# A change to a kernel

A Trainium2 kernel in raw Bass. Each change is traced through the code before it is run; then its result is given, and at the end why.

## The inputs

From the reference program:

~~~python
kernel_name = 'mk_decoder_preln_d4_seqx_r8_8d0b15'
~~~

The reference program's inputs, by name, type and shape:

~~~text
x: float32 [4, 256, 256]
ctx_1024: float32 [4, 256, 128]
fside_BxSx2_0: float32 [4, 256, 2]
L0_attn_W_qkv: float32 [768, 256]
L0_attn_W_out: float32 [256, 256]
L0_xattn_in_proj_w: float32 [256, 128]
L0_xattn_conv_w: float32 [256, 4]
L0_xattn_conv_b: float32 [256]
L0_xattn_x_proj_w: float32 [40, 256]
L0_xattn_dt_proj_w: float32 [256, 8]
L0_xattn_dt_proj_b: float32 [256]
L0_xattn_A_log: float32 [256, 16]
L0_xattn_D: float32 [256]
L0_ffn_gate_w: float32 [16, 256]
L0_ffn_w_gate: float32 [16, 176, 256]
L0_ffn_w_up: float32 [16, 176, 256]
L0_ffn_w_down: float32 [16, 256, 176]
L1_attn_wq: float32 [256, 256]
L1_attn_wk: float32 [256, 256]
L1_attn_wv: float32 [256, 256]
L1_attn_wo: float32 [256, 256]
L1_xattn_in_proj_w: float32 [256, 128]
L1_xattn_conv_w: float32 [256, 1, 4]
L1_xattn_conv_b: float32 [256]
L1_xattn_x_proj_w: float32 [40, 256]
L1_xattn_dt_proj_w: float32 [256, 8]
L1_xattn_dt_proj_b: float32 [256]
L1_xattn_A_log: float32 [256, 16]
L1_xattn_D: float32 [256]
L1_ffn_gate_w: float32 [1024, 256]
L1_ffn_up_w: float32 [1024, 256]
L1_ffn_down_w: float32 [256, 1024]
L2_attn_Wq: float32 [256, 256]
L2_attn_bq: float32 [256]
L2_attn_Wk: float32 [128, 256]
L2_attn_bk: float32 [128]
L2_attn_Wv: float32 [128, 256]
L2_attn_bv: float32 [128]
L2_attn_Wo: float32 [256, 256]
L2_attn_bo: float32 [256]
L2_attn_rand_matrix: float32 [8, 16]
L2_xattn_Wq: float32 [128, 128]
L2_xattn_bq: float32 [128]
L2_xattn_Wk: float32 [128, 128]
L2_xattn_bk: float32 [128]
L2_ffn_gate_w: float32 [8, 256]
L2_ffn_w_gate: float32 [8, 256, 176]
L2_ffn_w_up: float32 [8, 256, 176]
L2_ffn_w_down: float32 [8, 176, 256]
L2_ffn_sw_gate: float32 [256, 704]
L2_ffn_sw_up: float32 [256, 704]
L2_ffn_sw_down: float32 [704, 256]
L2_ffn_shared_gate_w: float32 [256, 1]
L3_attn_W_in: float32 [256, 256]
L3_attn_b_in: float32 [256]
L3_attn_W_decay: float32 [256, 256]
L3_attn_b_decay: float32 [256]
L3_attn_W_gate: float32 [256, 256]
L3_attn_b_gate: float32 [256]
L3_attn_W_out: float32 [256, 256]
L3_attn_b_out: float32 [256]
L3_attn_decay_bias: float32 [256]
L3_xattn_Wq: float32 [256, 256]
L3_xattn_Wkv: float32 [128, 512]
L3_xattn_Wout: float32 [256, 256]
L3_xattn_bout: float32 [256]
L3_ffn_gate_weight: float32 [64, 256]
L3_ffn_gate_up_proj: float32 [64, 192, 256]
L3_ffn_down_proj: float32 [64, 256, 96]
~~~

## The kernel

This version passes the check below. Parts that the changes do not touch are left out, as marked.

~~~python
from contextlib import ExitStack
import numpy as np
import concourse.bass as bass
from concourse import mybir
F32 = mybir.dt.float32
I32 = mybir.dt.int32
U32 = mybir.dt.uint32
BF16 = mybir.dt.bfloat16
F16 = mybir.dt.float16
ALU = mybir.AluOpType
ACT = mybir.ActivationFunctionType
AX_X = mybir.AxisListType.X
P = 128
B, S, D = 4, 256, 256
CTX = 128
T = B * S
# ... lines 17 to 19 left out
PAIR = 1024
NORMS = 12
EPS = 1e-5
TWO_PI = 2.0 * np.pi
SIN_SCALE = float(np.float32(TWO_PI * (1 - 2e-7)))
ROUND = 1.5 * 2.0 ** 23
N_STATE, D_CONV, DT_RANK = 16, 4, 8
# ... lines 27 to 29 left out
class Order:
# ... lines 31 to 35 left out
    def wait(self, eng):
        eng.wait_ge(self.sem, self.made if self.turn is None else self.turn + self.made)
    def link(self, eng, ins):
        self.mark(ins)
        self.wait(eng)
class Machine:
    def __init__(self, nc, ctx, dram):
# ... lines 43 to 51 left out
        self.psum = ctx.enter_context(nc.psum_tensor("psum", [P, 4 * PAIR], F32))
# ... lines 53 to 64 left out
    def sb(self, name, shape, dt=F32):
        return self.ctx.enter_context(self.nc.sbuf_tensor(name, shape, dt))
    def sem(self, name):
        if self.stage_sems is None:
            return self.ctx.enter_context(self.nc.semaphore(name))
        self.stage_sems += 1
        assert self.stage_sems <= STAGE_SEMS
        return self.ctx.enter_context(self.nc.semaphore(name, num=self.first_stage_sem + self.stage_sems - 1))
    def pair(self, i, rows=P):
        return self.psum[0:rows, i * PAIR:(i + 1) * PAIR]
# ... lines 75 to 86 left out
    def load_weights(self, eng, groups):
        for group in groups:
            for name in self.w_loaded[group][2]:
                eng.dma_start(self.w[name][:], self.dram[name]).then_inc(self.w_loaded[group][0], 16)
    def wait_weights(self, eng, group):
        eng.wait_ge(self.w_loaded[group][0], self.w_loaded[group][1])
def norm_vector(m, dve, n):
# ... lines 94 to 98 left out
        ins = nc.vector.bn_aggr(m.moments[:, t, :], m.stats[:, t, :])
    ins.then_inc(m.moments_ready, 1)
    dve.wait_ge(m.rstd_ready, n + 1)
    for t in range(TILES):
        nc.vector.tensor_scalar(m.h[:, t, :], m.resid[:, t, :], m.moments[:, t, 0:1], m.rstd[:, 1, t:t + 1],
                                ALU.subtract, ALU.mult).then_inc(m.h_ready, 1)
# ... lines 105 to 109 left out
def norm_tensor(m, pe, n):
    nc = m.nc
    for t in range(TILES):
        pe.wait_ge(m.h_ready, TILES * n + t + 1)
        for k in range(KD):
            at = k * PAIR + t * P
            ins = nc.tensor.transpose(m.psum[:, at:at + P], m.h[:, t, k * P:(k + 1) * P], m.ident[:])
# ... lines 117 to 125 left out
def wait_hT(m, eng, j, half=1):
    eng.wait_ge(m.hT_ready, 4 * j + 2 * (half + 1))
class Jobs:
# ... lines 129 to 138 left out
    def wait_room(self, eng, name):
        i = self.at(name) - 4
        if i >= 0:
            k = self.takers[i]
            eng.wait_ge(self.emptied[k], self.takers[:i + 1].count(k))
    def wait_filled(self, eng, name):
        eng.wait_ge(self.filled, self.at(name) + 1)
# ... lines 146 to 169 left out
def add_tokens(m, dve, jobs, names, scale=1.0, bias=None):
    nc = m.nc
    if bias is not None:
        m.dve_order.link(dve, nc.vector.tensor_tensor(m.resid[:], m.resid[:],
                                                      bias.unsqueeze(1).to_broadcast([P, TILES, D]), ALU.add))
# ... lines 175 to 251 left out
def state_space(m, layer, n):
# ... lines 253 to 270 left out
    SLOTS = 4
# ... lines 272 to 281 left out
    GROUPS = N_STATE // SLOTS
    with nc.Block(name=g + "block") as block:
        @block.sync
        def _(sp):
# ... lines 286 to 291 left out
            with sp.Fori(1, GROUPS) as i:
# ... lines 293 to 297 left out
        def _(pool):
# ... lines 299 to 318 left out
            with pool.Fori(0, GROUPS) as i:
                group(i, i * (SLOTS * KD))
        @block.tensor
        def _(pe):
# ... lines 323 to 344 left out
            def add(c, rhs, start, stop):
                for half in range(2):
                    cols = slice(half * HALF, (half + 1) * HALF)
                    ins = nc.tensor.matmul(m.pair(2 + c)[:, cols], lhsT=m.ident[:], rhs=rhs[:, cols], start=start,
# ... lines 349 to 352 left out
            def group(q0, last):
                for s in range(SLOTS):
                    for c in range(KD):
                        pe.wait_ge(read_ready, q0 + s * KD + c + 1 + KD)
                        add(c, read[c], False, last and s == SLOTS - 1).then_inc(summed, 1)
            with pe.Fori(0, GROUPS - 1) as i:
                group(i * (SLOTS * KD), False)
            group((GROUPS - 1) * SLOTS * KD, True)
            pe.wait_ge(product, KD)
            for q in range(2):
                for b in range(2 * q, 2 * q + 2):
                    for lh in range(2):
                        for c in range(KD):
                            at = q * PAIR + (2 * (b % 2) + lh) * D + c * P
                            src = conv[:, c, b * S + lh * P:b * S + (lh + 1) * P]
                            ins = nc.tensor.transpose(m.psum[:, at:at + P], src, m.ident[:])
                ins.then_inc(turned, 1)
        @block.scalar
        def _(act):
# ... lines 372 to 399 left out
            with act.Fori(0, GROUPS) as i:
# ... lines 401 to 407 left out
        def _(dve):
            o = m.dve_order
            dve.sem_inc(scanned, KD)
            dve.sem_inc(read_ready, KD)
# ... lines 412 to 436 left out
            dve.sem_inc(summed, KD)
            with dve.Fori(0, GROUPS) as i:
# ... lines 439 to 464 left out
    times(p, 2.0, relu, ALU.mult, ALU.add, out=delta).then_inc(delta_ready, 1)
ROUTED_BY = 9
GROUP = 4
BACKS = 3 * TILES
def by_steps(eng, groups, step, lag):
    for s in range(GROUP):
        step(0, s, True, False)
    with eng.Fori(1, groups) as i:
        for s in range(GROUP):
            step(i * GROUP, s, False, False)
    for s in range(lag):
        step(groups * GROUP, s, False, True)
def experts(m, n, j, tag, routed, top, rows, chunks, ahead, shared=0, normalize=False, floor=None):
    nc = m.nc
    E = routed
    R = routed + (1 if shared else 0)
    K = top
    F = rows * chunks
    PAD = 8 - top
    BLOCKS = -(-((K * T + E * (P - 1)) // P) // GROUP) * GROUP
    GROUPS = BLOCKS // GROUP
    FEWEST = K * T // P // GROUP
    GONE = -2.0
    sb, sem = m.sb, lambda s: m.sem(tag + s)
    router, iota, token = m.w[tag + "router"], m.w["iota"], m.w["token"]
    ring = lambda name, shape, count, dt=F32: [sb(tag + f"{name}{i}", shape, dt) for i in range(count)]
    combine = sb(tag + "combine", [P, TILES, E])
    probs = sb(tag + "probs", [P, TILES, routed + PAD])
    rest = sb(tag + "rest", [P, TILES, routed + PAD])
    best = sb(tag + "best", [P, TILES, 8])
    row = sb(tag + "row", [P, TILES])
    goes = sb(tag + "goes", [P, TILES, E])
    before = sb(tag + "before", [P, TILES + 1, E])
    number = sb(tag + "number", [P, TILES, E])
    slots = sb(tag + "slots", [P, TILES, E])
    picked = [sb(tag + f"picked{i}", [P, TILES, E]) for i in range(2)]
    over = sb(tag + "over", [P, E, TILES])
    blocks, ends, starts = (sb(tag + s, [P, E]) for s in ("blocks", "ends", "starts"))
# ... lines 503 to 515 stand in the diff
    lane_hot = ring("lane_hot", [P, P, TILES], 2, F16)
    block_hot = ring("block_hot", [P, BLOCKS, TILES], 2, F16)
    token_of = sb(tag + "token_of", [P, BLOCKS + 2], U32)
    token_now = ring("token_now", [P, 2], 2, U32)
    open_gate = sb(tag + "open_gate", [P, TILES]) if shared else None
    shared_y = ring("shared_y", [P, D], 2) if shared else None
    up = ring("up", [P, F], 2) if shared else None
    x = ring("x", [P, D], GROUP)
    xT = ring("xT", [P, KD, P], 2)
    w_in = sb(tag + "w_in", [P, ahead, KD, 2 * F])
    w_down = sb(tag + "w_down", [rows, ahead, chunks, D])
    place = lambda b: b & (ahead - 1)
    shared_place = lambda e: ahead - shared + e
    silu = ring("silu", [P, F], 2)
    gated = ring("gated", [P, F], 2)
    gatedT = ring("gatedT", [rows, chunks, P], 2)
    y = ring("y", [P, D], GROUP)
    hT_rows = m.hT[:].rearrange("p k (t d) -> p (k t) d", d=D)
    back = [b[:] for b in ring("back", [P, D], TILES)] + [b[:, t, :] for b in (m.h, hT_rows) for t in range(TILES)]
    h_rows = nc.dram_tensor(tag + "h_rows", (T, D), F32).ap()
    y_rows = nc.dram_tensor(tag + "y_rows", (BLOCKS * P, D), F32).ap()
    y_groups = y_rows.rearrange("(g b p) d -> g b p d", b=GROUP, p=P)
    bank = lambda i: m.psum[:, i * 512:(i + 1) * 512]
    logits = bank(4)[:, 0:TILES * R].rearrange("p (t e) -> p t e", e=R)
    rank = bank(5)[:, 0:TILES * E]
# ... lines 541 to 546 stand in the diff
    y_ps = [bank(i)[:, 0:D] for i in (6, 7)]
# ... lines 548 to 558 stand in the diff
    UNITS = shared * TILES
    if shared:
        assert shared == GROUP
        s_in_ps = [bank(i)[:, 0:2 * F] for i in (0, 1)]
        s_gT_ps = bank(2)[0:rows, 0:chunks * P].rearrange("p (c t) -> p c t", t=P)
        s_y_ps = [bank(i)[:, 0:D] for i in (3, 7)]
        s_in, s_silu, s_gate, s_turned, s_gT, s_down, s_weighed, s_added = (
            sem(s) for s in ("s_in", "s_silu", "s_gate", "s_turned", "s_gT", "s_down", "s_weighed", "s_added"))
    EARLIER = 16 if shared else 0
    def source(name, e):
        return m.dram[tag + name][bass.ds(e, 1)].rearrange("o p x -> (o p) x")
    def shared_tensor(pe, u):
        if u < UNITS:
            t, e = divmod(u, shared)
            if t == 0:
                pe.wait_ge(in_loaded[e], 16)
            if u >= 2:
                pe.wait_ge(s_silu, u - 1)
            for k in range(KD):
                ins = nc.tensor.matmul(s_in_ps[u % 2], lhsT=m.hT[:, k, t * P:(t + 1) * P], rhs=w_in[:, shared_place(e), k, :],
                                       start=(k == 0), stop=(k == KD - 1))
            ins.then_inc(s_in, 1)
        if 1 <= u <= UNITS:
# ... lines 582 to 585 left out
            for c in range(chunks):
                ins = nc.tensor.transpose(s_gT_ps[:, c, :], gated[v % 2][:, c * rows:(c + 1) * rows], m.ident[:])
# ... lines 588 to 609 left out
                act.wait_ge(s_turned, u)
                if u >= 3:
                    act.wait_ge(s_down, u - 2)
                nc.scalar.activation(gatedT[(u - 1) % 2][:], s_gT_ps, ACT.Copy).then_inc(s_gT, 1)
            if u >= shared and u % shared == 2:
                t = u // shared - 1
                act.wait_ge(s_down, (t + 1) * shared)
                if t >= 2:
                    act.wait_ge(s_added, t - 1)
                nc.scalar.activation(shared_y[t % 2][:], s_y_ps[t % 2], ACT.Copy,
                                     scale=open_gate[:, t:t + 1]).then_inc(s_weighed, 1)
    def shared_gpsimd(pool):
        def add(t):
            pool.wait_ge(s_weighed, t + 1)
            nc.gpsimd.tensor_tensor(m.resid[:, t, :], shared_y[t % 2][:], m.resid[:, t, :], ALU.add).then_inc(s_added, 1)
        for u in range(UNITS):
            pool.wait_ge(s_silu, u + 1)
            if u >= 2:
                pool.wait_ge(s_turned, u - 1)
            nc.gpsimd.tensor_tensor(gated[u % 2][:], silu[u % 2][:], up[u % 2][:], ALU.mult).then_inc(s_gate, 1)
# ... lines 630 to 640 stand in the diff
            for e in range(shared):
                at = shared_place(e)
                sp.dma_start(w_in[:, at, :, :].rearrange("p c x -> p (c x)"), source("w_in", routed + e)).then_inc(in_loaded[e], 16)
                sp.dma_start(w_down[:, at, :, :].rearrange("p c x -> p (c x)"), source("w_down", routed + e)).then_inc(
                    down_loaded[e], 16)
            sp.wait_ge(m.h_ready, TILES * (n + 1))
            sp.dma_start(h_rows.rearrange("(t p) d -> p t d", p=P), m.h[:]).then_inc(h_stored, 16)
            with sp.Fori(FEWEST, GROUPS) as i:
                sp.dma_start(y_groups[bass.ds(i, 1)].rearrange("o b p d -> p (o b) d"),
                             m.h[:, 0:GROUP, :]).then_inc(filled, 16)
            groups = group_count(sp)
            def step(base, s, first, last):
                e = sp.value_load(owners[0:1, bass.ds(base + s, 1)], min_val=0, max_val=E - 1)
                for w, name, used, loaded in ((w_in, "w_in", in_done, in_loaded), (w_down, "w_down", down_done, down_loaded)):
                    if first and shared and base + s >= ahead - shared:
                        sp.wait_ge(s_in if w is w_in else s_down, UNITS - shared + s + 1)
                    if not first:
                        sp.wait_ge(used, base + (s - ahead + 1))
                        sp.sem_inc(may_load, 1)
                    if not first or base or shared:
                        sp.wait_ge(loaded[s], base * (16 // GROUP) + (16 if shared else 0))
                    sp.sem_inc(may_load, 1)
                    sp.dma_start(w[:, bass.ds(place(base + s), 1), :, :].rearrange("p o c x -> p (o c x)"), source(name, e)).then_inc(
                        loaded[s], 16)
            for g in range(ahead // GROUP):
                for s in range(GROUP):
                    step(g * GROUP, s, True, False)
            with sp.Fori(ahead // GROUP, groups) as i:
                for s in range(GROUP):
                    step(i * GROUP, s, False, False)
        @block.gpsimd
        def _(pool):
# ... lines 673 to 676 left out
            groups = group_count(pool)
# ... lines 678 to 680 left out
            def next_tokens(i, s, first):
                half = (s + 1) // 2 % 2
                if half == 0 or not first:
                    for k in range(2):
                        pool.wait_ge(x_loaded[2 * half + k], i * 16 + (16 if half == 0 else 0))
                        pool.sem_inc(may_gather, 1)
                nc.gpsimd.tensor_copy(token_now[half][:], token_of[:, bass.ds(i * GROUP + s + 1, 2)]).then_inc(token_ready, 1)
            def gather(i, s, first):
                pool.wait_ge(token_ready, i * 2 + (1 + (s + 1) // 2 if s % 2 == 0 else (s + 1) // 2))
                pool.sem_inc(may_gather, 1)
                if not first:
                    pool.wait_ge(x_turned, i * GROUP + (s - GROUP + 1))
                    pool.sem_inc(may_gather, 1)
                nc.gpsimd.indirect_dma_start(
                    x[s][:], None, h_rows, bass.IndirectOffsetOnAxis(ap=token_now[s // 2][:, s % 2:s % 2 + 1], axis=0)).then_inc(
                        x_loaded[s], 16)
                if s % 2:
                    next_tokens(i, s, first)
            for s in range(GROUP):
                gather(0, s, True)
# ... lines 701 to 710 stand in the diff
                    if q >= BACKS:
                        pool.wait_ge(accumulated, q - BACKS + 1)
                    nc.gpsimd.indirect_dma_start(
                        back[q % BACKS], None, y_rows, bass.IndirectOffsetOnAxis(ap=slot_index[:, c, t:t + 1], axis=0)).then_inc(
                            back_loaded[q % BACKS], 16)
        @block.tensor
        def _(pe):
            norm_tensor(m, pe, n)
            m.wait_weights(pe, tag)
            for t in range(TILES):
                if t % 4 == 0:
                    wait_hT(m, pe, j, half=t // 4)
                for k in range(KD):
                    ins = nc.tensor.matmul(logits[:, t, :], lhsT=m.hT[:, k, t * P:(t + 1) * P], rhs=router[:, k, :],
                                           start=(k == 0), stop=(k == KD - 1))
            ins.then_inc(routed_ready, 1)
            m.wait_weights(pe, "routing")
            def count():
                pe.wait_ge(goes_ready, 1)
# ... lines 730 to 739 left out
            def list_tokens(c):
                pe.wait_ge(lanes_ready, c + 1)
                pe.wait_ge(tokens_ready, c + 1)
                for t in range(TILES):
                    ins = nc.tensor.matmul(table, lhsT=lane_hot[c % 2][:, :, t], rhs=block_hot[c % 2][:, :, t],
                                           start=(c + t == 0), stop=(c == K - 1 and t == TILES - 1))
                ins.then_inc(tabled, 1)
            for u in range(UNITS + 2 if shared else 0):
                if u == ROUTED_BY:
                    count()
                if u == ROUTED_BY + 4:
                    list_owners()
                shared_tensor(pe, u)
                if ROUTED_BY + 14 <= u < ROUTED_BY + 14 + K:
                    list_tokens(u - ROUTED_BY - 14)
            if shared:
                pe.wait_ge(s_weighed, TILES)
            else:
                count()
# ... lines 759 to 764 stand in the diff
                turn = lambda d: base * (16 // GROUP) + ((s - d) // GROUP + 1) * 16 + (EARLIER if d else 0)
                if not last:
                    pe.wait_ge(x_loaded[s % GROUP], turn(0))
                    if not first or s >= 2:
                        pe.wait_ge(xT_ready, base + (s - 1))
                    for k in range(KD):
                        ins = nc.tensor.transpose(xT_ps[s % 2][:, k, :], x[s % GROUP][:, k * P:(k + 1) * P], m.ident[:])
                    ins.then_inc(x_turned, 1)
                if (not first or s >= 1) and (not last or s < 1):
                    d = s - 1
                    pe.wait_ge(xT_ready, base + (d + 1))
                    pe.wait_ge(in_loaded[d % GROUP], turn(1))
                    if not first or d >= 2:
                        pe.wait_ge(gate_done, base + (d - 1))
                    for k in range(KD):
                        ins = nc.tensor.matmul(in_ps[d % 2], lhsT=xT[d % 2][:, k, :], rhs=w_in[:, bass.ds(place(base + d), 1), k, :].rearrange("p o x -> p (o x)"),
                                               start=(k == 0), stop=(k == KD - 1))
                    ins.then_inc(in_done, 1)
                if (not first or s >= 2) and (not last or s < 2):
# ... lines 784 to 787 left out
                    for c in range(chunks):
                        ins = nc.tensor.transpose(gT_ps[d % 2][:, c, :], gated[d % 2][:, c * rows:(c + 1) * rows],
                                                  m.ident[:])
                    ins.then_inc(g_turned, 1)
                if not first or s >= 3:
                    d = s - 3
                    pe.wait_ge(gT_ready, base + (d + 1))
                    pe.wait_ge(down_loaded[d % GROUP], turn(3))
# ... lines 796 to 801 left out
            by_steps(pe, groups, step, 3)
        @block.scalar
        def _(act):
# ... lines 805 to 811 left out
            for s in range(GROUP):
                act.sem_inc(y_stored[s], 16)
            groups = group_count(act)
            act.wait_ge(filled, (GROUPS - FEWEST) * 16)
            def step(base, s, first, last):
                if not last:
# ... lines 818 to 821 left out
                if (not first or s >= 1) and (not last or s < 1):
# ... lines 823 to 827 left out
                if not first:
# ... lines 829 to 831 left out
                    act.dma_start(dst, y[d % GROUP][:]).then_inc(y_stored[d % GROUP], 16)
            by_steps(act, groups, step, 4)
        @block.vector
        def _(dve):
            o = m.dve_order
            def pick(src, dst):
                for c in range(K):
                    o.mark(nc.vector.scalar_tensor_tensor(out=picked[c % 2][:], in0=number[:], scalar=float(c + 1),
                                                          in1=src[:], op0=ALU.is_equal, op1=ALU.mult))
                    if c:
                        dve.wait_ge(o.sem, o.made - 1)
                        o.mark(nc.vector.tensor_reduce(dst[:, c - 1, :], picked[(c - 1) % 2][:], AX_X, ALU.add))
                        o.wait(dve)
                o.wait(dve)
                o.link(dve, nc.vector.tensor_reduce(dst[:, K - 1, :], picked[(K - 1) % 2][:], AX_X, ALU.add))
# ... lines 847 to 851 left out
            o.mark(nc.vector.memset(token_of[:, BLOCKS:], 0.0))
            o.mark(nc.vector.tensor_copy(counting[:], iota[:].unsqueeze(2).to_broadcast([P, P, TILES])))
            o.mark(nc.vector.tensor_copy(number16[:], token[:]))
            o.mark(nc.vector.tensor_scalar(limits[:], iota[:, 0:TILES], float(P), None, ALU.mult))
            o.mark(nc.vector.tensor_scalar(earlier[:], iota[:, 0:TILES], float(K), None, ALU.mult))
            o.mark(nc.vector.tensor_scalar(turns[:], iota[:, 0:GROUPS], float(GROUP), None, ALU.mult))
            dve.wait_ge(routed_ready, 1)
            o.link(dve, nc.vector.tensor_reduce(row[:], logits[:, :, 0:routed], AX_X, ALU.max))
            nc.vector.tensor_tensor(probs[:, :, 0:routed], logits[:, :, 0:routed],
                                    row[:].unsqueeze(2).to_broadcast([P, TILES, routed]), ALU.subtract).then_inc(less_max, 1)
            dve.wait_ge(exps, 1)
            o.link(dve, nc.vector.tensor_reduce(row[:], probs[:, :, 0:routed], AX_X, ALU.add))
            o.link(dve, nc.vector.reciprocal(row[:], row[:]))
            o.link(dve, nc.vector.tensor_tensor(probs[:, :, 0:routed], probs[:, :, 0:routed],
                                                row[:].unsqueeze(2).to_broadcast([P, TILES, routed]), ALU.mult))
# ... lines 867 to 871 left out
                o.mark(nc.vector.match_replace(out=rest[:, t, :], in_to_replace=best[:, t, :], in_values=probs[:, t, :],
                                               imm_value=GONE))
            o.wait(dve)
            o.link(dve, nc.vector.tensor_scalar(goes[:, :, 0:routed], rest[:, :, 0:routed], GONE, None, ALU.is_equal))
            for t in range(TILES):
                o.link(dve, nc.vector.tensor_tensor(before[:, t + 1, :], before[:, t, :], goes[:, t, :], ALU.add))
            dve.sem_inc(goes_ready, 1)
            o.link(dve, nc.vector.tensor_tensor(combine[:, :, 0:routed], probs[:, :, 0:routed], goes[:, :, 0:routed],
                                                ALU.mult))
            flat = lambda a: a[:].rearrange("p t e -> p (t e)")
            o.link(dve, nc.vector.tensor_tensor_scan(flat(number), flat(goes), flat(goes), 0.0, ALU.add, ALU.max))
            o.link(dve, nc.vector.tensor_tensor(number[:], number[:], earlier[:].unsqueeze(2).to_broadcast([P, TILES, E]),
                                                ALU.subtract))
            o.link(dve, nc.vector.tensor_tensor(number[:], number[:], goes[:], ALU.mult))
            dve.wait_ge(counted, 1)
            o.link(dve, nc.vector.tensor_tensor(over[:], counts.unsqueeze(2).to_broadcast([P, E, TILES]),
                                                limits[:].unsqueeze(1).to_broadcast([P, E, TILES]), ALU.is_gt))
            o.link(dve, nc.vector.tensor_reduce(blocks[:], over[:], AX_X, ALU.add))
            o.link(dve, nc.vector.tensor_tensor_scan(ends[:], blocks[:], blocks[:], 0.0, ALU.add, ALU.max))
            o.link(dve, nc.vector.tensor_scalar(starts[:], ends[:], token[:, 0:1], None, ALU.is_le))
# ... lines 892 to 901 stand in the diff
            o.link(dve, nc.vector.tensor_tensor(starts[:], ends[:], blocks[:], ALU.subtract))
            o.link(dve, nc.vector.tensor_scalar(starts[:], starts[:], float(P), None, ALU.mult))
            o.link(dve, nc.vector.tensor_tensor(slots[:], rank.rearrange("p (t e) -> p t e", e=E),
                                                starts[:].unsqueeze(1).to_broadcast([P, TILES, E]), ALU.add))
            pick(slots, slot)
# ... lines 907 to 912 stand in the diff
            for c in range(K):
                if c >= 2:
                    dve.wait_ge(tabled, c - 1)
                o.mark(nc.vector.tensor_tensor(block_hot[c % 2][:], counting[:, 0:BLOCKS, :],
                                               block16[:, c, :].unsqueeze(1).to_broadcast([P, BLOCKS, TILES]), ALU.is_equal))
                nc.vector.tensor_tensor(lane_hot[c % 2][:], counting[:], lane16[:, c, :].unsqueeze(1).to_broadcast([P, P, TILES]),
                                        ALU.is_equal).then_inc(lanes_ready, 1)
                dve.wait_ge(o.sem, o.made)
                nc.vector.tensor_tensor(block_hot[c % 2][:], block_hot[c % 2][:],
                                        number16[:].unsqueeze(1).to_broadcast([P, BLOCKS, TILES]), ALU.mult).then_inc(
                                            tokens_ready, 1)
# ... lines 924 to 929 stand in the diff
                if (not first or s >= 2) and (not last or s < 2):
                    d = s - 2
                    dve.wait_ge(g_turned, base + (d + 1))
                    if not first or d >= 2:
                        dve.wait_ge(down_done, base + (d - 1))
                    nc.vector.tensor_copy(gatedT[d % 2][:], gT_ps[d % 2]).then_inc(gT_ready, 1)
                if (not first or s >= 1) and (not last or s < 1):
                    d = s - 1
                    dve.wait_ge(silu_done, base + (d + 1))
                    if not first or d >= 2:
                        dve.wait_ge(g_turned, base + (d - 1))
                    nc.vector.tensor_tensor(gated[d % 2][:], silu[d % 2][:], in_ps[d % 2][:, F:2 * F],
                                            ALU.mult).then_inc(gate_done, 1)
                if not first or s >= 3:
                    d = s - 3
                    dve.wait_ge(down_done, base + (d + 1))
                    if not first:
                        dve.wait_ge(y_stored[d % GROUP], base * (16 // GROUP) + (d // GROUP + 1) * 16)
                    nc.vector.tensor_copy(y[d % GROUP][:], y_ps[d % 2]).then_inc(y_ready, 1)
            by_steps(dve, groups, step, 3)
            if normalize:
                o.link(dve, nc.vector.tensor_reduce(row[:], combine[:, :, 0:routed], AX_X, ALU.add))
# ... lines 952 to 954 left out
                o.link(dve, nc.vector.tensor_tensor(combine[:, :, 0:routed], combine[:, :, 0:routed],
                                                    row[:].unsqueeze(2).to_broadcast([P, TILES, routed]), ALU.mult))
            pick(combine, weight)
            for q in range(K * TILES):
                c, t = divmod(q, TILES)
                dve.wait_ge(back_loaded[q % BACKS], q // BACKS * 16 + 16)
                if c:
                    dve.wait_ge(accumulated, (c - 1) * TILES + t + 1)
                nc.vector.scalar_tensor_tensor(
                    out=m.resid[:, t, :], in0=back[q % BACKS], scalar=weight[:, c, t:t + 1], in1=m.resid[:, t, :],
                    op0=ALU.mult, op1=ALU.add).then_inc(accumulated, 1)
# ... lines 966 to 977 left out
class Attention:
    LAG = 16
    BLOCK = 8
# ... lines 981 to 984 left out
    ONES = float(np.array([0x3F803F80], np.uint32).view(np.float32)[0])
    def __init__(self, m, tag, heads, causal):
# ... lines 987 to 998 left out
        sb, sem = m.sb, lambda s: m.sem(tag + s)
# ... lines 1000 to 1015 left out
        self.ident = sb(tag + "ident", [P, P], BF16)
        if causal:
            self.after = sb(tag + "after", [P, P], BF16)
        (self.rot_ready, self.high, self.residue_ready, self.middle, self.split, self.ones_ready, self.v_ones,
         self.v_ready, self.ident_ready, self.turn_filled, self.turn_emptied, self.neg_ready, self.scored, self.exp_done,
         self.mixed_filled, self.mixed_ready, self.inv_ready,
         self.whole_ready) = (
            sem(s) for s in ("rot_ready", "high", "residue", "middle", "split", "ones", "v_ones", "v_ready", "ident",
# ... lines 1024 to 1044 left out
    def bank(self, i):
        return self.m.psum[:, i * 512:(i + 1) * 512]
# ... lines 1047 to 1058 left out
    def rest_vector(self, dve, i, scale):
# ... lines 1060 to 1063 left out
        nc.vector.scalar_tensor_tensor(out=self.residue[i % 2], in0=x, scalar=scale, in1=parts[:, 0, :], op0=ALU.mult,
                                       op1=ALU.subtract).then_inc(self.residue_ready, 1)
    def low_vector(self, dve, i):
        parts = self.parts[i]
        dve.wait_ge(self.middle, i + 1)
        self.m.nc.vector.tensor_tensor(parts[:, 2, :], self.residue[i % 2], parts[:, 1, :],
                                       ALU.subtract).then_inc(self.split, 1)
    def load(self, eng, i, c, x):
        base, tile = (64 * c, 0) if self.sides == 2 else (0, c * self.hpc)
        cols = slice(self.SPANS[i][0] * S, self.SPANS[i][1] * S)
        for r, part in enumerate((self.Q_PARTS, self.K_PARTS)[x]):
            rows = slice(base + r * self.hd, base + (r + 1) * self.hd)
            src = self.scratch[x, part, c].rearrange("(h f) t -> f h t", f=self.hd)
            eng.dma_start(self.packed["qk"[x]][rows, tile:tile + self.hpc, cols], src[:, :, cols]).then_inc(self.loaded[i], 16)
    def sync(self, sp):
        def store(c, x, cols, done):
            sp.dma_start(self.scratch[x, :, c, :, cols].rearrange("k p t -> p k t"), self.parts[2 * c + x][:, :, cols]).then_inc(
                done, 16)
# ... lines 1082 to 1100 left out
    def gpsimd(self, pool, meanwhile):
        nc, o = self.m.nc, self.m.pool_order
        nc.gpsimd.memset(self.packed["k"][:].bitcast(F32), self.ONES).then_inc(self.ones_ready, 1)
        for k in range(self.n // self.BLOCK):
# ... lines 1105 to 1116 left out
            o.link(pool, nc.gpsimd.tensor_tensor(rest, x, parts[:, :, :, 0, :], ALU.subtract))
            o.link(pool, nc.gpsimd.tensor_copy(parts[:, :, :, 1, :], rest))
            nc.gpsimd.tensor_tensor(parts[:, :, :, 2, :], rest, parts[:, :, :, 1, :], ALU.subtract).then_inc(self.neg_ready, 1)
# ... lines 1120 to 1126 left out
    def tensor(self, pe, before_last):
# ... lines 1128 to 1134 left out
        def natural(i):
# ... lines 1136 to 1146 left out
            else:
                for qt in range(2):
# ... lines 1149 to 1152 left out
                    ins = nc.tensor.matmul(out[:, at:at + P], lhsT=self.ident[:], rhs=self.after[:], start=False, stop=True)
            ins.then_inc(self.turn_filled, 1)
        def turned(i):
# ... lines 1156 to 1167 left out
            else:
                for kt in range(2):
# ... lines 1170 to 1172 left out
                    ins = nc.tensor.matmul(out[:, kt * S:kt * S + P], lhsT=self.after[:], rhs=self.ident[:], start=False,
# ... lines 1174 to 1190 left out
        def negative(k):
            pe.wait_ge(self.neg_ready, k + 1)
            out = room("neg", k)
            for qt in range(2):
                lhs = self.neg_parts[k % 2][:, qt, :, :, :].rearrange("p c r h -> p (c r h)")
                ins = nc.tensor.matmul(out[0:3 * self.BLOCK, qt * P:(qt + 1) * P], lhsT=lhs, rhs=self.ident[:], start=True,
                                       stop=True)
            ins.then_inc(self.turn_filled, 1)
        def back(k):
            pe.wait_ge(self.mixed_ready, 2 * k + 2)
            out = room("out", k)
            for qt in range(2):
                for half in range(2):
                    at = qt * S + half * P
                    src = self.mixed[(2 * k + half) % 4][:, qt * P:(qt + 1) * P]
                    ins = nc.tensor.transpose(out[:, at:at + P], src, m.ident[:])
            ins.then_inc(self.turn_filled, 1)
        def features(b):
            pe.wait_ge(self.turn_emptied, self.slot("out", (b + 1) * self.heads // self.BLOCK - 1) + 1)
            out = room("outT", b)
            for c in range(KD):
                for qt in range(2):
                    at = c * S + qt * P
                    ins = nc.tensor.transpose(out[:, at:at + P], self.out[:, 2 * b + qt, c * P:(c + 1) * P], m.ident[:])
# ... lines 1215 to 1218 left out
        last = n // self.BLOCK - 1
        for s0 in range(0, n + 40, step):
            for s in range(s0, s0 + step):
                for kind, i in self.slots_of(s):
                    if (kind, i) == ("out", last):
# ... lines 1224 to 1248 left out
    def vector(self, dve, before_last):
        nc, n, hd = self.m.nc, self.n, self.hd
        last = ("outT", B - 1)
        for s in range(n + 40):
            for kind, i in self.slots_of(s):
                if (kind, i) == last:
# ... lines 1255 to 1258 left out
                if kind == "max":
# ... lines 1260 to 1262 left out
                    ins = nc.vector.tensor_reduce(self.neg[k % 2][:, :, hl],
                                                  bank[:, 0:self.keys].rearrange("p (q k) -> p q k", q=self.maxima), AX_X,
# ... lines 1265 to 1269 left out
                elif kind == "out":
# ... lines 1271 to 1277 left out
                    ins = nc.vector.tensor_tensor(dst, src[:, :, :, 0:hd],
                                                  self.inv[:].unsqueeze(3).to_broadcast([P, 2, self.BLOCK, hd]), ALU.mult)
# ... lines 1280 to 1287 left out
def softmax_attention(m, n, j, tag, heads, causal):
# ... lines 1289 to 1297 left out
    ends = Jobs(m, tag + "end", 2, [("out0", "vector"), ("out1", "vector")])
    tmp = [t.rearrange("p (b s) -> p b s", s=S) for t in a.tmp]
    if self_attn:
        tables = [w(x)[:].unsqueeze(1).to_broadcast([P, B, S]) for x in ("cos", "sin")]
    else:
        turns = [m.sb(tag + f"turns{i}", [P, T]) for i in range(2)]
        whole = a.rotated
        tables = [t[:].rearrange("p (b s) -> p b s", s=S) for t in turns]
        turns_ready, table_ready, biased = m.sem(tag + "turns"), m.sem(tag + "table"), m.sem(tag + "biased")
    with nc.Block(name=tag + "block") as block:
# ... lines 1308 to 1311 left out
        def _(pool):
            a.gpsimd_ones(pool)
            norm_gpsimd(m, pool, n)
            def add_bias():
                if not self_attn:
                    m.wait_weights(pool, tag)
                    pool.wait_ge(m.h_ready, TILES * (n + 1))
                    nc.gpsimd.tensor_tensor(m.resid[:], m.resid[:], w("o_b")[:].unsqueeze(1).to_broadcast([P, TILES, D]),
# ... lines 1320 to 1322 left out
        def _(pe):
# ... lines 1324 to 1335 left out
            src = m.hT if self_attn else m.ctxT[:].unsqueeze(1)
# ... lines 1337 to 1340 left out
            def out(name, batches):
                pe.wait_ge(a.turn_emptied, a.slot("outT", batches - 1) + 1)
                project_tokens(m, pe, ends, (name,), lambda k, t: m.hT[:, k, (t + 4 * ends.at(name)) * P:][:, 0:P],
# ... lines 1344 to 1351 left out
        def _(act):
            norm_scalar(m, act, j)
            if not self_attn:
                act.wait_ge(turns_ready, 2)
                for i in range(2):
                    nc.scalar.activation(turns[i][:], turns[i][:], ACT.Sin, scale=SIN_SCALE).then_inc(table_ready, 1)
# ... lines 1358 to 1367 left out
            act.sem_inc(a.v_ready, 2)
# ... lines 1369 to 1374 left out
        def _(dve):
# ... lines 1376 to 1380 left out
            nc.vector.tensor_copy(a.ident[:], m.ident[:]).then_inc(a.ident_ready, 1)
            if not self_attn:
                jobs.wait_filled(dve, "angle")
                ps = jobs.pair("angle")
                o.mark(nc.vector.tensor_scalar(turns[0][:], ps, 0.25, None, ALU.add))
                nc.vector.tensor_copy(turns[1][:], ps).then_inc(jobs.empty("angle"), 1)
                dve.wait_ge(jobs.emptied["vector"], 1)
                for i in range(2):
                    o.mark(nc.vector.tensor_scalar(whole[i], turns[i][:], ROUND, -ROUND, ALU.add, ALU.add))
                o.wait(dve)
                for i in range(2):
                    nc.vector.tensor_tensor(turns[i][:], turns[i][:], whole[i], ALU.subtract).then_inc(turns_ready, 1)
                dve.wait_ge(table_ready, 2)
            def turn(i):
# ... lines 1395 to 1397 left out
                dve.sem_inc(a.rot_ready, 1)
# ... lines 1399 to 1408 left out
            def add(name):
                q = ends.at(name)
                ends.wait_filled(dve, name)
                r = m.resid[:, 4 * q:4 * q + 4, :]
                nc.vector.tensor_tensor(r, ends.pair(name).rearrange("p (t d) -> p t d", d=D), r,
                                        ALU.add).then_inc(ends.empty(name), 1)
# ... lines 1415 to 1420 left out
def feature_attention(m, n, j):
# ... lines 1422 to 1440 left out
    (rotated, turns_ready, feats_ready, v_ready, pair_done, weight_done, value_done, att_done) = (
        m.sem(tag + s) for s in ("rotated", "turns", "feats", "v_ready", "pair", "weight", "value", "att"))
    def head_products(eng, ops, c, t, step, done):
        if step == 0:
            q = feats[f"q{c}"][:, t * P:(t + 1) * P].rearrange("p (h f) -> p h f", f=HD)
            k = feats["k0"][:, t * P:(t + 1) * P].rearrange("p (h f) -> p h f", f=HD)
            ops.tensor_tensor(pair_prod[c][:], q.unsqueeze(1).to_broadcast([P, HPC, HPC, HD]),
                              k.unsqueeze(2).to_broadcast([P, HPC, HPC, HD]), ALU.mult).then_inc(done, 1)
        else:
            g = weight[c].rearrange("p k q -> p q k").unsqueeze(2).to_broadcast([P, HPC, HD, HPC])
            vt = v[:, t, :].rearrange("p (k d) -> p d k", d=HD).unsqueeze(1).to_broadcast([P, HPC, HD, HPC])
            ops.tensor_tensor(value_prod[c][:], g, vt, ALU.mult).then_inc(done, 1)
# ... lines 1453 to 1456 left out
    with nc.Block(name=tag + "block") as block:
# ... lines 1458 to 1482 left out
        def _(pe):
# ... lines 1484 to 1512 left out
            for c in range(KD):
                jobs.wait_room(pe, f"t{c}")
                for t in range(TILES):
                    ins = nc.tensor.transpose(jobs.pair(f"t{c}")[:, t * P:(t + 1) * P], m.h[:, t, c * P:(c + 1) * P],
                                              m.ident[:])
# ... lines 1518 to 1534 left out
        def _(dve):
# ... lines 1536 to 1538 left out
            tables = [w(t)[:].unsqueeze(1).to_broadcast([P, B, S]) for t in ("cos", "sin")]
# ... lines 1540 to 1547 left out
            nc.vector.tensor_tensor(v[:], jobs.pair("v").rearrange("p (t d) -> p t d", d=P),
                                    w("v_b")[:].unsqueeze(1).to_broadcast([P, TILES, P]), ALU.add).then_inc(jobs.empty("v"), 1)
            dve.wait_ge(jobs.empty("v"), 2 * len(chunks) + 1)
            dve.sem_inc(v_ready, 1)
# ... lines 1552 to 1555 left out
            o.link(dve, nc.vector.tensor_scalar(flat, flat, float(1 / TWO_PI), None, ALU.mult))
            for i, (k, c) in enumerate(chunks):
# ... lines 1558 to 1561 left out
                r = norm[:, i, :, :].rearrange("p t h -> p (t h)").unsqueeze(2).to_broadcast([P, TILES * HPC, HD])
# ... lines 1563 to 1566 left out
                nc.vector.tensor_tensor(f, f, whole[:], ALU.subtract).then_inc(turns_ready, 1)
                dve.wait_ge(turns_ready, i + 1)
            dve.wait_ge(feats_ready, 3)
            def sum_values(c, t):
                dve.wait_ge((value_done, pool_value)[c], t + 1)
                out = att[:, t, c * P:(c + 1) * P].rearrange("p (h d) -> p h d", d=HD)
                nc.vector.tensor_reduce(out, value_prod[c][:], AX_X, ALU.add).then_inc(att_done, 1)
            for t in range(TILES):
                head_products(dve, nc.vector, 0, t, 0, pair_done)
                for c in range(KD):
# ... lines 1577 to 1579 left out
                    nc.vector.tensor_reduce(weight[c], pair_prod[c][:], AX_X, ALU.add).then_inc(weight_done, 1)
# ... lines 1581 to 1587 left out
def context_mixing(m, n, j):
# ... lines 1589 to 1600 left out
    with nc.Block(name=tag + "block") as block:
# ... lines 1602 to 1605 left out
        def _(pe):
# ... lines 1607 to 1622 left out
            for half in range(2):
                name = f"t{half}"
                jobs.wait_room(pe, name)
                for b in range(2 * half, 2 * half + 2):
                    for nt in range(2):
                        for mt in range(2):
                            at = (b % 2 * 2 + nt) * S + mt * P
                            ins = nc.tensor.transpose(jobs.pair(name)[:, at:at + P],
                                                      att[:, 2 * b + mt, nt * P:(nt + 1) * P], m.ident[:])
# ... lines 1632 to 1655 left out
        def _(dve):
            o = m.dve_order
            norm_vector(m, dve, n)
            for half in range(2):
                name = f"e{half}"
                jobs.wait_filled(dve, name)
                nc.vector.tensor_reduce(neg_max[:, 4 * half:4 * half + 4], jobs.pair(name).rearrange("p (t s) -> p t s", s=S),
                                        AX_X, ALU.max, negate=True).then_inc(max_ready, 1)
            dve.wait_ge(jobs.emptied["scalar"], 4)
            o.link(dve, nc.vector.reciprocal(sums[:], sums[:]))
            nc.vector.tensor_tensor(att[:], att[:], sums[:].unsqueeze(2).to_broadcast([P, TILES, S]),
                                    ALU.mult).then_inc(att_ready, 1)
            add_tokens(m, dve, jobs, ("out0", "out1"))
def gated_recurrence(m, n, j):
# ... lines 1670 to 1679 left out
    with nc.Block(name=tag + "block") as block:
# ... lines 1681 to 1707 left out
        def _(dve):
# ... lines 1709 to 1711 left out
            for c in range(KD):
# ... lines 1713 to 1715 left out
                o.mark(nc.vector.tensor_tensor(x, x, part[:], ALU.subtract))
# ... lines 1717 to 1722 left out
def mx_scale(ops, x, scale):
    n = x.shape[-1] // MX_BLOCK
    blocks = x.rearrange("p (b e) -> p b e", e=MX_BLOCK)
    return ops.tensor_tensor(blocks, blocks, scale.unsqueeze(2).to_broadcast([P, n, MX_BLOCK]), ALU.mult)
def mx_round(m, eng, ops, o, x, work, scale, inv, scaled=True):
# ... lines 1728 to 1730 left out
    spread = lambda a: a.unsqueeze(2).to_broadcast([P, n, MX_BLOCK])
    o.link(eng, nc.vector.tensor_reduce(scale, blocks(x), AX_X, ALU.max, apply_absolute_value=True))
    o.link(eng, ops.tensor_scalar(scale, scale, 1.0 / FP8_MAX, 1e-30, ALU.mult, ALU.max))
    o.link(eng, nc.vector.reciprocal(inv, scale))
    o.link(eng, ops.tensor_tensor(blocks(x), blocks(x), spread(inv), ALU.mult))
    o.link(eng, ops.tensor_scalar(work.bitcast(I32), x.bitcast(I32), 0x7F800000, None, ALU.bitwise_and))
    o.link(eng, ops.tensor_scalar(work, work, 2.0 ** -6, 1.5 * 2.0 ** 20, ALU.max, ALU.mult))
    o.link(eng, ops.tensor_tensor(x, x, work, ALU.add))
    ins = ops.tensor_tensor(x, x, work, ALU.subtract)
    if not scaled:
        return ins
    o.link(eng, ins)
    return mx_scale(ops, x, scale)
def mx_feed_forward(m, n, j):
# ... lines 1745 to 1765 left out
    with nc.Block(name=tag + "block") as block:
# ... lines 1767 to 1771 left out
        def _(pool):
            norm_gpsimd(m, pool, n)
            for i, (x, done) in enumerate(rounded):
                pool.wait_ge(unscaled, i + 1)
                mx_scale(nc.gpsimd, x, scales[i % 2][:]).then_inc(done, 1)
        @block.tensor
        def _(pe):
            def turn_weight(i):
# ... lines 1780 to 1783 left out
                for k in range(2):
                    for f in range(KI):
# ... lines 1786 to 1790 left out
                        ins = nc.tensor.transpose(m.pair(2 + k)[:, f * P:(f + 1) * P], src, m.ident[:])
# ... lines 1792 to 1804 left out
            def turn(t):
# ... lines 1806 to 1808 left out
                for f in range(KI):
                    ins = nc.tensor.transpose(m.pair(2)[:, f * P:(f + 1) * P], inner[:, f * P:(f + 1) * P], m.ident[:])
# ... lines 1811 to 1820 left out
            for half in range(2):
                for t in range(4 * half, 4 * half + 4):
                    for k in range(KD):
                        ins = nc.tensor.transpose(m.pair(k)[:, t * P:(t + 1) * P], m.h[:, t, k * P:(k + 1) * P], m.ident[:])
# ... lines 1825 to 1864 left out
        def _(dve):
# ... lines 1866 to 1868 left out
            for i, (x, done) in enumerate(rounded):
# ... lines 1870 to 1895 left out
def weights(m):
# ... lines 1897 to 1904 left out
    m.ident = m.w["ident"]
# ... lines 1906 to 1908 left out
WEIGHTS = {
    "consts": [("ident", [P, P]), ("carry", [P, T]), ("ctxT", [P, T])],
# ... lines 1911 to 1932 left out
def decoder(nc, dram, out):
    with ExitStack() as ctx:
# ... lines 1935 to 1937 left out
        m.gather_sems = {tag: ([m.sem(tag + f"x_loaded{i}") for i in range(GROUP)],
# ... lines 1939 to 1992 left out
def constants():
    c = {}
    c["ident"] = np.eye(P, dtype=np.float32)
# ... lines 1996 to 2015 left out
    axis, which = f % 8 // 4, f % 4 // 2
    turns = freq[which] / TWO_PI * np.where(f % 2, 1, -1)
    c["l3x_freq"] = np.where(axis[None, :] == np.arange(2)[:, None], turns[None, :], 0).astype(np.float32)
# ... lines 2019 to 2104 left out
~~~

## The check

Each version is built for the chip and then run in the instruction-level simulator with its race detector on. The run must end, and the outputs must be finite and agree with the reference within bounds. A version can fail by a data race, a semaphore race, a deadlock, NaN or inf, wrong values, a read of memory that it has not written, or a refusal by the build. The simulator fills memory that was never written with NaN and refuses most reads of bytes that still belong to an earlier tile.

## Change 1, to the kernel above

~~~diff
--- before.py
+++ after.py
@@ -503,13 +503,14 @@
     limits = sb(tag + "limits", [P, TILES])
     earlier = sb(tag + "earlier", [P, TILES])
     turns = sb(tag + "turns", [P, GROUPS])
-    begun = sb(tag + "begun", [P, K, GROUPS])
     slot, weight, block_of = (sb(tag + s, [P, K, TILES]) for s in ("slot", "weight", "block_of"))
     slot_index = sb(tag + "slot_index", [P, K, TILES], U32)
-    owner, groups_f = sb(tag + "owner", [P, 1]), sb(tag + "groups_f", [P, K])
+    owner, groups_f = sb(tag + "owner", [P, 1]), sb(tag + "groups_f", [P, 1])
     owners_diag = sb(tag + "owners_diag", [P, P])
     owners = sb(tag + "owners", [1, P], I32)
-    more_turns = sb(tag + "more_turns", [1, K], I32)
+    more_turns = sb(tag + "more_turns", [1, 1], I32)
+    latest = sb(tag + "latest", [P, K])
+    last_block = sb(tag + "last_block", [1, K], I32)
     counting = sb(tag + "counting", [P, P, TILES], F16)
     block16, lane16 = (sb(tag + s, [P, K, TILES], F16) for s in ("block16", "lane16"))
     number16 = sb(tag + "number16", [P, TILES], F16)
@@ -541,6 +542,7 @@
     counts = bank(6)[:, 0:E]
     owner_row = bank(6)[:, 0:P]
     table = bank(4)[:, 0:BLOCKS]
+    latest_rows = m.psum[0:1, 5 * 512:5 * 512 + K * P]
     xT_ps = [bank(i)[:, 0:D].rearrange("p (k t) -> p k t", t=P) for i in (0, 1)]
     in_ps = [bank(i)[:, 0:2 * F] for i in (2, 3)]
     gT_ps = [bank(i)[0:rows, 0:chunks * P].rearrange("p (c t) -> p c t", t=P) for i in (4, 5)]
@@ -548,11 +550,11 @@
     (routed_ready, less_max, exps, shared_ready, goes_ready, counted, owner_ready, owners_filled, lists_ready,
      lanes_ready, tokens_ready, tabled, table_ready, h_stored, token_ready, x_turned, xT_ready,
      in_done, silu_done, gate_done, g_turned, gT_ready, down_done, y_ready, filled, may_gather, may_load,
-     accumulated) = (
+     accumulated, latest_ready, latest_turned, last_ready) = (
         sem(s) for s in ("logits", "less_max", "exps", "shared", "goes", "counted", "owner", "owners_filled",
                          "lists", "lanes", "tokens", "tabled", "table", "h_stored", "token", "x_turned",
                          "xT", "in_done", "silu", "gate", "g_turned", "gT", "down_done", "y", "filled",
-                         "may_gather", "may_load", "accumulated"))
+                         "may_gather", "may_load", "accumulated", "latest", "latest_turned", "last"))
     in_loaded, down_loaded, y_stored = (
         [sem(f"{s}{i}") for i in range(GROUP)] for s in ("in_loaded", "down_loaded", "y_stored"))
     x_loaded, back_loaded = m.gather_sems[tag]
@@ -630,11 +632,9 @@
             if u >= shared and u % shared == 3:
                 add(u // shared - 1)
         add(TILES - 1)
-    def groups_of(eng, c):
-        return eng.value_load(more_turns[0:1, c:c + 1], min_val=0, max_val=GROUPS - 1) + 1
     def group_count(eng):
         eng.wait_ge(lists_ready, 2)
-        return eng.value_load(more_turns[0:1, K - 1:K], min_val=FEWEST - 1, max_val=GROUPS - 1) + 1
+        return eng.value_load(more_turns[0:1, 0:1], min_val=0, max_val=GROUPS - FEWEST) + FEWEST
     with nc.Block(name=tag + "block") as block:
         @block.sync
         def _(sp):
@@ -701,10 +701,12 @@
             with pool.Fori(1, groups) as i:
                 for s in range(GROUP):
                     gather(i, s, False)
+            pool.wait_ge(last_ready, 1)
+            pool.sem_inc(may_gather, 1)
             for c in range(K):
-                done = groups if c == K - 1 else groups_of(pool, c)
+                last = pool.value_load(last_block[0:1, c:c + 1], min_val=0, max_val=BLOCKS - 1)
                 for s in range(GROUP):
-                    pool.wait_ge(y_stored[s], done * 16 + 16)
+                    pool.wait_ge(y_stored[s], ((last + GROUP - s) >> 2) * 16 + 16)
                     pool.sem_inc(may_gather, 1)
                 for t in range(TILES):
                     q = c * TILES + t
@@ -759,6 +761,11 @@
                 list_owners()
                 for c in range(K):
                     list_tokens(c)
+            pe.wait_ge(latest_ready, 1)
+            for c in range(K):
+                ins = nc.tensor.matmul(latest_rows[:, c * P:(c + 1) * P], lhsT=latest[:, c:c + 1], rhs=m.ident[:], start=True,
+                                       stop=True)
+            ins.then_inc(latest_turned, 1)
             groups = group_count(pe)
             pe.wait_ge(table_ready, 1)
             def step(base, s, first, last):
@@ -892,10 +899,9 @@
             o.link(dve, nc.vector.tensor_reduce(owner[:], starts[:], AX_X, ALU.add))
             o.link(dve, nc.vector.tensor_scalar(owner[:], owner[:], float(E - 1), None, ALU.min))
             nc.vector.tensor_scalar(owners_diag[:], m.ident[:], owner[:, 0:1], None, ALU.mult).then_inc(owner_ready, 1)
-            o.link(dve, nc.vector.tensor_tensor(begun[:], ends[:, E - K:E].unsqueeze(2).to_broadcast([P, K, GROUPS]),
-                                                turns[:].unsqueeze(1).to_broadcast([P, K, GROUPS]), ALU.is_gt))
-            o.link(dve, nc.vector.tensor_reduce(groups_f[:], begun[:], AX_X, ALU.add))
-            o.link(dve, nc.vector.tensor_scalar(more_turns[:], groups_f[0:1, :], 1.0, None, ALU.subtract))
+            o.link(dve, nc.vector.tensor_scalar(turns[:], turns[:], ends[:, E - 1:E], None, ALU.is_lt))
+            o.link(dve, nc.vector.tensor_reduce(groups_f[:], turns[:], AX_X, ALU.add))
+            o.link(dve, nc.vector.tensor_scalar(more_turns[:, 0:1], groups_f[0:1, :], float(FEWEST), None, ALU.subtract))
             dve.sem_inc(lists_ready, 1)
             dve.wait_ge(owners_filled, 1)
             nc.vector.tensor_copy(owners[:], owner_row[0:1, :]).then_inc(lists_ready, 1)
@@ -907,6 +913,7 @@
             o.link(dve, nc.vector.tensor_scalar(block_of[:], slot[:], 1.0 / P, -(P - 1) / (2.0 * P), ALU.mult, ALU.add))
             o.link(dve, nc.vector.tensor_scalar(block_of[:], block_of[:], ROUND, None, ALU.add))
             o.link(dve, nc.vector.tensor_scalar(block_of[:], block_of[:], ROUND, None, ALU.subtract))
+            nc.vector.tensor_reduce(latest[:], block_of[:], AX_X, ALU.max).then_inc(latest_ready, 1)
             o.mark(nc.vector.tensor_copy(block16[:], block_of[:]))
             o.link(dve, nc.vector.scalar_tensor_tensor(out=lane16[:], in0=block_of[:], scalar=-float(P), in1=slot[:],
                                                        op0=ALU.mult, op1=ALU.add))
@@ -924,6 +931,9 @@
             dve.wait_ge(tabled, K)
             nc.vector.tensor_copy(token_of[:, 0:BLOCKS], table).then_inc(table_ready, 1)
             o.link(dve, nc.vector.tensor_copy(slot_index[:], slot[:]))
+            dve.wait_ge(latest_turned, 1)
+            nc.vector.tensor_reduce(last_block[:], latest_rows.rearrange("o (c p) -> o c p", p=P), AX_X, ALU.max).then_inc(
+                last_ready, 1)
             groups = group_count(dve)
             dve.sem_inc(y_ready, 1)
             def step(base, s, first, last):
~~~

### Trace

**Step 1. The hunks in order.**
- Buffers: `begun` goes; `groups_f` becomes `[P, 1]`, `more_turns` `[1, 1]`; `latest` `[P, K]` and `last_block` `[1, K]` I32 are new.
- PSUM: `latest_rows` is partition 0, bank 5, from column 0, `K * P` floats.
- Semaphores: `latest_ready`, `latest_turned`, `last_ready` are added.
- `groups_of` goes; `group_count` reads `more_turns[0:1, 0:1]` and adds `FEWEST`.
- Pool: waits `last_ready`, loads `last_block[c]`, and waits on each `y_stored[s]` for `((last + GROUP - s) >> 2) * 16 + 16`.
- PE: K one-row matmuls into `latest_rows`.
- DVE: the group count is computed in place in `turns`; a max over `block_of` makes `latest`; a max over `latest_rows` makes `last_block`.

**Step 2. Space and semaphore numbers.** `begun` frees K*GROUPS*4 bytes per partition, and the new buffers take a few words, so SBUF does not tighten noticeably. Three more stage semaphores meet `assert self.stage_sems <= STAGE_SEMS`. The value of `STAGE_SEMS` is in left-out lines, so this stays open.

**Step 3. Is the group count the same number?** `turns` holds 0, 4, 8, and so on. `ALU.is_lt` against `ends[:, E - 1:E]` marks each group that begins before the total, and the add gives ceil(total / 4). With a total of 18 the marks are 0, 4, 8, 12, 16, which is 5. Subtracting `FEWEST` and adding it back gives 5. The total is at least K*T/P, so the difference is not negative. Each op is an `o.link`, so the in-place write is visible to the reduce. `sem_inc(lists_ready, 1)` still comes after the linked write of `more_turns`.

**Step 4. Is `latest` complete before PE reads it?** Both rounding operations on `block_of` are linked, then `tensor_reduce(latest[:], block_of[:], AX_X, ALU.max).then_inc(latest_ready, 1)` runs. PE holds `pe.wait_ge(latest_ready, 1)`. The stationary operand is `[128, 1]` and the moving one `[128, 128]`, so each output is `[1, 128]`. Small integers times an identity remain exact enough. A max with an I32 result is not an accumulation in low precision.

**Step 5. Does bank 5 still hold anything live?** `rank = bank(5)[:, 0:TILES*E]` is last read by the linked `slots` operation, which precedes `block_of` and thus `latest_ready`. Each new matmul has `start=True` on separate columns; the Trainium skill's PSUM page says such a flag clears bits and not data, so the earlier rows survive. K up to 4 fits one bank; each output of 128 floats lies in one bank in any case.

The next writer of bank 5 is `gT_ps[1]`, for block 1. It needs `gated[1]`, which DVE writes after issuing the `last_block` reduce. The wait for that transpose is in a left-out part, but the product itself is a later DVE instruction in a strict FIFO. `norm_vector` relies on the last `bn_aggr` for the earlier ones in the same manner. No conflict is shown here.

**Step 6. Can DVE and PE block each other?** DVE waits `tabled` K, copies the table, increments `table_ready`, then waits `latest_turned`. PE issues `list_tokens`, then `latest_ready`, the matmuls, then `group_count` and `table_ready`. Every PE wait is met by a DVE instruction placed before DVE's wait on `latest_turned`. In the shared case PE also waits `s_weighed`, served by ACT and Pool from printed code without the new semaphores. No cycle appears.

**Step 7. Is the count per slot right?** Take `last = 17`. Slot 0 holds 0, 4, 8, 12, 16: (17+4)>>2 = 5. Slot 1: 20>>2 = 5. Slot 2: 19>>2 = 4. Slot 3: 18>>2 = 4. With `last = 0` slot 3 gives 1>>2 = 0. ACT preloads 16 by `act.sem_inc(y_stored[s], 16)`, hence the final `+ 16`. Successive stores of one slot do not overlap, since DVE waits for the prior store before refilling `y`. The gathered rows themselves are therefore stored.

**Step 8. Which stores are no longer waited for?** The old code for c = K-1 waited `groups * 16 + 16` on all four slots, covering every issued store. Work still runs in whole groups: `by_steps(act, groups, step, 4)` issues `act.dma_start(dst, y[d % GROUP][:])` for all 4*groups blocks. With a total of 18 and 5 groups, blocks 18 and 19 are stored as padding. For c = K-1 `last` is 17, so slots 2 and 3 are awaited at 4*16+16 = 80, while their final value is 96.

The other waiter on `y_stored` is DVE, for reuse of `y`. Its last wait, for the final group (i = 4), is 4*16+16 = 80 as well. The printed ACT code ends at `by_steps`. So no printed wait covers the last stores of slots 2 and 3. They are ordered neither before the gathers nor before the stage's end. Only a total divisible by 4 avoids this.

**Step 9. What can those stores meet?** They write `y_rows`, while Pool's `indirect_dma_start(back[...], None, y_rows, ...)` names the whole of `y_rows` as source. The `filled` transfers write the groups from FEWEST onward, though slots never point past the total; that suggests an indirect read is taken over the full tensor. On that reading the stores of blocks 18 and 19 are unordered with the gathers, and for c = 0 even more stores are.

The old code also began c < K-1 with `groups_of` possibly below `groups`, which weakens this reading, though rounding to groups can make the two equal. Independently, the stores read `y[2]` and `y[3]` after the stage may have closed, where the next stage's buffers and numbered semaphores can take the same places. The lines that close the stage are left out.

**Step 10. Remaining places.** `last_block` is read by Pool after `last_ready`, so its bytes are written. Whether a register expression admits `>>` in a wait is not shown; `&` is used in `place`.

**Step 11. Weighing.** The arithmetic and the PSUM reuse hold. The weak point is the dropped full wait: padding stores of the last group are left without any wait. The likeliest first report is unordered access to `y_rows` or the reused `y` bytes; a semaphore race on `y_stored` is second, the semaphore limit third. A pass needs actual-address tracking and a closing wait that is not printed. The forecast is a data race.

Verdict before the run: it fails with a data race (chance of passing: 36 in 100).

### Result

The version failed with a semaphore race.

~~~text
SemaphoreRace: SP (I-3230) clears semaphore 245:l0f_y_stored3 from 240 to 0 but is not ordered after these increments of it, which may then land after it:
  Activation (I-2734) (incremented it to 240)
~~~

## Trying a fix

Step 8 found the missing full wait. `l0f_y_stored3` reaches 240 = 14 * 16 + 16, so this run has 14 groups; DVE's last wait there is 13 * 16 + 16 = 224. ACT, which issues every store, must wait for the total before SP clears the semaphore.

~~~diff
--- before.py
+++ after.py
@@ -839,4 +839,6 @@
                     act.dma_start(dst, y[d % GROUP][:]).then_inc(y_stored[d % GROUP], 16)
             by_steps(act, groups, step, 4)
+            for s in range(GROUP):
+                act.wait_ge(y_stored[s], groups * 16 + 16)
         @block.vector
         def _(dve):
~~~

Each slot gets 16 up front and 16 per group, so `groups * 16 + 16` is exactly reachable and covers the padding stores and their reads of `y`. Pool keeps its per-choice waits. The race closes if the end of the block orders SP after ACT, which is likely. The remaining risk is a hidden race on `y_rows`, but the run got past the gathers of `l0f` without reporting one. Chance of passing: 86 in 100.

The patched version passed the check.

The pass confirms that the count of all stores was the missing wait, and that the end of the block orders SP after ACT; the patched version was not run on a chip. The patch cures the fault and keeps every narrowed Pool wait; ACT now stays until its last stores land. "ACT, which issues every store, must wait" is too strong: Pool, after its last gathers, could hold the same wait.

## Why change 1 failed

The rule that decides the case comes from the message: a clear has to be ordered after every earlier increment of the semaphore. Before the change, `done = groups if c == K - 1` gave that order: Pool awaited all four slots at their final count.

The DMA page of the Trainium skill says the increment lands after the data. On a chip, one that lands after the clear would leave a stale count in a reused stage semaphore; the last gathers give the stores time to land, but order nothing (not run).

The trace in hindsight. Steps 9 and 11 went wrong. Step 8 had already shown that slots 2 and 3 end unawaited, "ordered neither before the gathers nor before the stage's end". Step 9 then leaned to the reading that an indirect read "is taken over the full tensor", and step 11 ranked `y_rows` and the `y` bytes above the semaphore. The remark in step 9 that numbered semaphores can take the same places in the next stage holds, and it points at the fault reported.

The printed `m.sem` hands out fixed numbers with `num=self.first_stage_sem + self.stage_sems - 1`, which points to stage semaphores being recycled and reset. An increment by one of ACT's stores that nothing awaits meets that reset whatever the addresses are.

The patched version keeps the short wait for every c, the last included, and gathers the same `y_rows`. ACT's new wait orders nothing before those gathers. Its pass speaks against the full-tensor reading as far as the race check goes; it does not settle why the `filled` transfers are there.

The open points on `STAGE_SEMS` and `>>` came to nothing: the failing version built and ran. Step 5 was not contradicted: the patched version passed with the same lines on bank 5.

To carry over. When a wait on a DMA completion semaphore is narrowed to the data actually needed, check that some wait still reaches the final count of every slot, padding transfers included, before the semaphore is cleared or reused.
